# A change to a kernel

A Trainium2 kernel in raw Bass. Each change is traced through the code before it is run; then its result is given, and at the end why.

## The inputs

The reference program's inputs, by name, type and shape:

~~~text
x: float32 [6250, 128]
src: int32 [206250]
dst: int32 [206250]
L0_gnn_W1: float32 [128, 128]
L0_gnn_b1: float32 [128]
L0_gnn_W2: float32 [256, 128]
L0_gnn_b2: float32 [128]
L0_gnn_W3: float32 [128, 128]
L0_gnn_b3: float32 [128]
L1_gnn_we_dst: float32 [128]
L1_gnn_we_src: float32 [128]
L1_gnn_be: float32 []
L1_gnn_w_proj: float32 [128, 128]
L1_gnn_b_proj: float32 [128]
L1_gnn_w1: float32 [256, 128]
L1_gnn_b1: float32 [128]
L1_gnn_w2: float32 [128, 128]
L1_gnn_b2: float32 [128]
L1_gnn_gamma: float32 [128]
L1_gnn_beta: float32 [128]
~~~

## The kernel

This version passes the check below. Parts that the changes do not touch are left out, as marked.

~~~python
import concourse.bass as bass
from concourse import mybir
from contextlib import ExitStack
N = 6250
E = 206250
F = 128
T = 128
TILES = -(-E // T)
PASS = 52
PASSES = TILES // PASS
GT = 4
GROUPS = PASS // GT
SC = PASS // 2
HC = SC // 2
LD = HC
ROWS = 124
COLS = TILES // ROWS
CH = 512
CHUNKS = N // CH
SB = CH // 128
STEPS = CHUNKS + 1
BLOCKS = SB * STEPS
NP = BLOCKS * 128
LP, LR = divmod(N - CHUNKS * CH, SB)
EVEN, ODD = (STEPS + 1) // 2, STEPS // 2
RP = 125
TAB = 132
EPS = 1e-5
SLOPE = 0.01
NEG = -1.0e38
assert TILES == PASS * PASSES == ROWS * COLS and PASS == GT * GROUPS
assert CHUNKS % 2 == 0 and LP > 0 and LR > 0 and N % RP == 0
def build(nc, x, src, dst, W1, b1, W2, b2, W3, b3, we_dst, we_src, be, w_proj, b_proj,
          w1, bb1, w2, bb2, gamma, beta, out):
    fp32, bf16, i32 = mybir.dt.float32, mybir.dt.bfloat16, mybir.dt.int32
    ALU, ACT = mybir.AluOpType, mybir.ActivationFunctionType
    ds = bass.ds
    nc.disable_value_cache = True
    p_tab = nc.dram_tensor("p_tab", (NP, F), fp32, kind="Internal").ap()
    q_tab = nc.dram_tensor("q_tab", (NP, F), fp32, kind="Internal").ap()
    x1_tab = nc.dram_tensor("x1_tab", (NP, TAB), fp32, kind="Internal").ap()
    meta = nc.dram_tensor("meta", (4, TILES * T), bf16, kind="Internal").ap()
    ld_d = nc.dram_tensor("ld_d", (1, NP), fp32, kind="Internal").ap()
    den_d = nc.dram_tensor("den_d", (1, N), fp32, kind="Internal").ap()
    inv_d = nc.dram_tensor("inv_d", (1, N), fp32, kind="Internal").ap()
    cont_d = nc.dram_tensor("cont_d", (1, TILES), fp32, kind="Internal").ap()
    ctx = ExitStack()
    with ctx:
        def sb(name, shape, dt=fp32):
            return ctx.enter_context(nc.sbuf_tensor(name, shape, dt))
        def sem(name):
            return ctx.enter_context(nc.semaphore(name))
        ident, iota_n, ones = sb("ident", [128, 128]), sb("iota_n", [128, 128]), sb("ones", [128, 128])
        W1s, W2s, Wpq, W3s = sb("W1s", [128, 128]), sb("W2s", [128, 2, 128]), sb("Wpq", [128, 2, 128]), sb("W3s", [128, 128])
        wprojs, w1s, w2s = sb("wprojs", [128, 128]), sb("w1s", [128, 2, 128]), sb("w2s", [128, 128])
# ... lines 56 to 65 left out
        X = sb("X", [128, BLOCKS, TAB])
        accT = sb("accT", [128, NP])
        G = sb("G", [128, PASS, TAB])
        ZW = 21760
        Z = sb("Z", [128, ZW])
# ... lines 71 to 75 left out
        def z(shape, dt=fp32):
# ... lines 77 to 88 left out
            if len(shape) == 3:
                part = part.rearrange("p (a b c) -> p a b c", a=shape[0], b=shape[1])
            return part
        D = z([COLS, T + 2], i32)
        S0 = z([COLS, T], i32)
# ... lines 94 to 96 left out
        xTs = [z([CH]) for _ in range(2)]
        hTs = [z([CH]) for _ in range(2)]
        pqs = [z([SB, 256]) for _ in range(2)]
        top[0] = 0
        Pwin = z([PASS, 128])
        bc = z([2, PASS * T], bf16)
        SQ = [z([CH], bf16) for _ in range(3)]
        OH = [z([CH]) for _ in range(3)]
        M1 = [z([CH]) for _ in range(3)]
        S = [z([CH]) for _ in range(3)]
        STs = [z([CH]) for _ in range(3)]
        EOH = [z([GT, 128]) for _ in range(3)]
        top[0] = 0
        cacc = z([NP])
        H = cacc
        z2 = top[0]
        near = z([2, SC * T], bf16)
        SQ2 = z([HC * T], bf16)
        OH2 = [z([HC * T]) for _ in range(2)]
        EQ = [z([HC, 128]) for _ in range(2)]
        LWd = z([2, SC * SC])
        Gs = [z([128]) for _ in range(4)]
        LW = z([2, 128])
        mts = [z([3, T], bf16) for _ in range(2)]
        fw, bk, mM, low, lg = (z([T]) for _ in range(5))
        dif, exd = z([T + 1]), z([T + 1])
        top[0] = z2
        rec, Y, mn, mx, ex, ctxb, h1 = ([z([CH]) for _ in range(2)] for _ in range(7))
        outs = [z([SB, 128]) for _ in range(2)]
        inv = z([N])[0:1, :]
        dens = sb("dens", [128, N // RP])
        stg = [sb(f"stg{i}", [128, CH]) for i in range(2)]
        lrow = [EQ[p].rearrange("p a b -> p (a b)")[0:1, 0:CH] for p in range(2)]
        lprod = [EQ[p][:, SB:2 * SB, :] for p in range(2)]
        nrm = [OH2[p].rearrange("p (a b) -> p a b", a=HC)[:, 0:SB, :] for p in range(2)]
        run = sb("run", [128, 2, SC + 1])
        carry = sb("carry", [128, 1])
        evr = sb("evr", [128, 2, 2, SC])
        bank = [ctx.enter_context(nc.psum_tensor(f"bank{i}", [128, 512], fp32)) for i in range(8)]
        weights_in, x_in, lists_in, base_in, rows_in = (sem(n) for n in ("weights_in", "x_in", "lists_in", "base_in", "rows_in"))
        consts, pads, prep = sem("consts"), sem("pads"), sem("prep")
        x_st = [sem(f"x_st{i}") for i in range(2)]
        xt_tr, xt_cp, h_mm, h_ev, pq_mm, pq_ev = (sem(n) for n in ("xt_tr", "xt_cp", "h_mm", "h_ev", "pq_mm", "pq_ev"))
        pq_out = [sem(f"pq_out{i}") for i in range(2)]
        meta_out, cont_out, list_tr, list_ev = sem("meta_out"), sem("cont_out"), sem("list_tr"), sem("list_ev")
        idx_ok = sem("idx_ok")
        landed = [sem(f"landed{g}") for g in range(GROUPS)]
        win_in = [sem(f"win_in{g}") for g in range(GROUPS)]
        bc_in = [sem(f"bc_in{i}") for i in range(2)]
        dist_ok, oh_ok, x_mm, relu_ok, v_mm, scan_ok, s_tr, st_ok, eoh_ok, o_mm, acc_ok = (sem(n) for n in (
            "dist_ok", "oh_ok", "x_mm", "relu_ok", "v_mm", "scan_ok", "s_tr", "st_ok", "eoh_ok", "o_mm", "acc_ok"))
        n1_st, n1_tr, n1_add, n1_bn, stat_ok, sq_ok = (sem(n) for n in ("n1_st", "n1_tr", "n1_add", "n1_bn", "stat_ok", "sq_ok"))
        sc1_ok, nm_ok, lp_ok, ls_ok, cp_ok, n1_t2, x1t_ok, ld_mm, ldb_ok, tab_out = (sem(n) for n in (
            "sc1_ok", "nm_ok", "lp_ok", "ls_ok", "cp_ok", "n1_t2", "x1t_ok", "ld_mm", "ldb_ok", "tab_out"))
        cleared = sem("cleared")
        meta_in = [sem(f"meta_in{i}") for i in range(2)]
        rows_landed = [sem(f"rows_landed{i}") for i in range(2)]
        ld_put, lw_tr, lw_ok, near_in, lw_in = [sem(f"ld_put{i}") for i in range(2)], sem("lw_tr"), sem("lw_ok"), [sem(f"near_in{i}") for i in range(2)], [sem(f"lw_in{i}") for i in range(2)]
        sq2_a, oh2_ok, z_ld, z_mm, low_ok, lg_ok, sc_ok, last_tr, run_ok, run_tr, cr, dif_ok, exp_ok, ev_tr, ev_ok = (sem(n) for n in (
            "sq2_a", "oh2_ok", "z_ld", "z_mm", "low_ok", "lg_ok", "sc_ok", "last_tr", "run_ok", "run_tr", "cr", "dif_ok", "exp_ok", "ev_tr", "ev_ok"))
        eq_ok, gs_ok, t_mm, sum_ok = sem("eq_ok"), sem("gs_ok"), sem("t_mm"), sem("sum_ok")
        y_ok, c_mm, mm_ok, ex_ok, ctx_ok, h1_mm, h1_ok, h2_mm, h2_ok, bn_ok = (sem(n) for n in (
            "y_ok", "c_mm", "mm_ok", "ex_ok", "ctx_ok", "h1_mm", "h1_ok", "h2_mm", "h2_ok", "bn_ok"))
        aff_ok, n2_st, n2_tr, n2_add, n2_bn, stat2_ok, sq2_ok, sc2_ok, nm2_ok = (sem(n) for n in (
            "aff_ok", "n2_st", "n2_tr", "n2_add", "n2_bn", "stat2_ok", "sq2_ok", "sc2_ok", "nm2_ok"))
        den_out, den_in, inv_ok, inv_out, inv_in, rec_ok = (sem(n) for n in ("den_out", "den_in", "inv_ok", "inv_out", "inv_in", "rec_ok"))
        out_done = [sem(f"out_done{i}") for i in range(2)]
        turns = {e: sem(f"turns_{e}") for e in ("pool", "act", "dve", "dve_waits", "pe", "sp")}
        def after(eng, s, n):
            if not isinstance(n, int) or n > 0:
                eng.wait_ge(s, n)
        def settle(eng, name):
            eng.sem_inc(turns[name], 1)
        def over(eng, full, stages, width=None, tail=None):
            lag = max(k for k, _ in stages)
            first = 4
            def step(h, p, static):
                for k, f in stages:
                    if static and not 0 <= h - k <= full:
                        continue
                    f(h - k, (p - k) % 2, tail if static and h - k == full else width)
            for h in range(first):
                step(h, h % 2, True)
            assert lag <= first and full % 2 == 0
            with eng.Fori(first // 2, full // 2) as i:
                step(i * 2, 0, False)
                step(i * 2 + 1, 1, False)
            for h in range(full, full + 1 + lag):
                step(h, h % 2, True)
        def groups(eng, stages):
            def a_pass(i, upto=GROUPS):
                for g in range(upto):
                    for k, f in stages:
                        gg, ii = (g - k, i) if g >= k else (g - k + GROUPS, i - 1)
                        if isinstance(i, int) and (ii < 0 or ii >= PASSES):
                            continue
                        f(ii * GROUPS + gg, gg, ii)
            a_pass(0)
            with eng.Fori(1, PASSES) as i:
                a_pass(i)
            a_pass(PASSES, max(k for k, _ in stages))
        def bases(engine, t, n):
            _, got = nc.values_load_multi_w_load_instructions(base[0:1, ds(t, n)], engines=(engine,), min_val=0, max_val=NP - 128,
                                                             skip_runtime_bounds_check_because="a destination is a node, so below N")
            return got
        def step_of(h):
            return X[:, ds(h * SB, SB), 0:F]
        def block_of(h, b):
            return X[:, ds(h * SB + b, 1), 0:F].rearrange("p a b -> p (a b)")
        def in_order(a):
            return a.rearrange("f (q b) -> f q b", b=SB)
        def by_block(a):
            return a.rearrange("f (b q) -> f q b", b=SB)
        def used2(k, g):
            return k if g == 0 else k - 1
        def ring(g):
            return 2 if g == GROUPS - 1 else g % 2
        def stage(eng, unit, parity):
            def f(h, p, w):
                if p == parity:
                    after(eng, xt_tr, h - 1)
                    settle(eng, ("pool", "dve_waits")[parity])
                    unit.tensor_copy(stg[p][:, :].rearrange("p (b f) -> p b f", b=SB), step_of(h)).then_inc(x_st[p], 2)
            return f
        block = ctx.enter_context(nc.Block())
        @block.sync
        def _(sp):
# ... lines 224 to 231 left out
            def store_pq(h, p, w):
                sp.wait_ge(pq_ev, 2 * h + 2)
                settle(sp, "sp")
                for tab, o in ((p_tab, 0), (q_tab, 128)):
                    sp.dma_start(tab[ds(h * CH, CH), :].rearrange("(p b) f -> p b f", b=SB),
                                 pqs[p][:, :, o:o + 128]).then_inc(pq_out[p], 16)
# ... lines 238 to 251 left out
            def windows(i, g):
                at = bases(mybir.EngineType.SP, i * PASS + g * GT, GT)
                after(sp, x_mm, (i - 1) * GROUPS + g + 1)
                settle(sp, "sp")
                for j in range(GT):
                    sp.dma_start(Pwin[:, g * GT + j, :], p_tab[ds(at[j], 128), :]).then_inc(win_in[g], 16)
            def spread(i, half):
                a, b = ((0, 7), (7, GROUPS))[half]
                after(sp, scan_ok, (i - 1) * GROUPS + b)
                after(sp, dist_ok, (i - 1) * GROUPS + b)
                settle(sp, "sp")
                for k in range(2):
                    sp.dma_start(bc[:, k, a * CH:b * CH],
                                 meta[k:k + 1, ds(i * (PASS * T) + a * CH, (b - a) * CH)].broadcast_to([128, (b - a) * CH])).then_inc(bc_in[half], 16)
            def first_layer(i):
                spread(i, 0)
                for g in range(7):
                    windows(i, g)
                spread(i, 1)
                for g in range(7, GROUPS):
                    windows(i, g)
# ... lines 273 to 275 left out
            def store_tab(h, p, w):
                sp.wait_ge(cp_ok, h + 1)
                sp.wait_ge(ls_ok, h + 1)
                settle(sp, "sp")
                sp.dma_start(x1_tab[ds(h * CH, CH), :].rearrange("(p b) f -> p b f", b=SB), X[:, ds(h * SB, SB), :]).then_inc(tab_out, 16)
            def store_ld(h, p, w):
                sp.wait_ge(ldb_ok, h + 1)
                settle(sp, "sp")
                sp.dma_start(ld_d[:, ds(h * CH, CH)], lrow[p]).then_inc(ld_put[p], 16)
# ... lines 285 to 287 left out
            def load_group(i, s):
# ... lines 289 to 295 left out
                sp.dma_start(mts[s][0:SC], meta[1:4, ds(q * (SC * T), SC * T)].rearrange("k (t e) -> t k e", e=T)).then_inc(meta_in[s], 16)
                sp.dma_start(near[:, s, :], meta[0:1, ds(q * (SC * T), SC * T)].broadcast_to([128, SC * T])).then_inc(near_in[s], 16)
                for c in range(2):
                    at = bases(mybir.EngineType.SP, q * SC + c * HC, HC)
                    for j in range(HC):
                        sp.dma_start(LW[c * HC + j:c * HC + j + 1, s, :], ld_d[0:1, ds(at[j], 128)]).then_inc(lw_in[s], 16)
            for s in range(2):
                load_group(0, s)
            with sp.Fori(1, PASSES) as i:
                for s in range(2):
                    load_group(i, s)
            sp.wait_ge(sum_ok, TILES)
            sp.dma_start(den_d[:, :], cacc[127:128, 0:N]).then_inc(den_out, 16)
            sp.wait_ge(den_out, 16)
# ... lines 310 to 314 left out
            def store_out(h, p, w):
                sp.wait_ge(nm2_ok, h + 1)
                settle(sp, "sp")
                if w:
                    sp.dma_start(out[CHUNKS * CH:N - LR, :].rearrange("(p b) f -> p b f", b=SB), outs[p][0:LP]).then_inc(out_done[p], 16)
                    sp.dma_start(out[N - LR:N, :].rearrange("(p b) f -> p b f", b=LR), outs[p][LP:LP + 1, 0:LR, :]).then_inc(out_done[p], 16)
                else:
                    sp.dma_start(out[ds(h * CH, CH), :].rearrange("(p b) f -> p b f", b=SB), outs[p]).then_inc(out_done[p], 16)
# ... lines 323 to 326 left out
        def _(pool):
# ... lines 328 to 332 left out
            nc.gpsimd.memset(X[:, :, F:F + 1], 1.0).then_inc(pads, 1)
            nc.gpsimd.iota(iota_n[:, :], pattern=[[1, 128]], base=0, channel_multiplier=0, allow_small_or_imprecise_dtypes=True).then_inc(consts, 1)
            nc.gpsimd.iota(neg_p, pattern=[[0, 1]], base=0, channel_multiplier=-1, allow_small_or_imprecise_dtypes=True).then_inc(consts, 1)
            nc.gpsimd.memset(ones[:, :], 1.0).then_inc(consts, 1)
            nc.gpsimd.memset(eps[:, :], EPS).then_inc(consts, 1)
            nc.gpsimd.memset(run[:, :, :], NEG).then_inc(consts, 1)
# ... lines 339 to 345 left out
            pool.dma_start(D[0:1, 0, 1:T + 2], dst[0:T + 1].rearrange("(a n) -> a n", a=1)).then_inc(lists_in, 16)
            pool.dma_start(D[1:ROWS, 0, 0:T + 2], bass.AP(dst.tensor, T - 1, [[T, ROWS - 1], [1, T + 2]])).then_inc(lists_in, 16)
            pool.dma_start(D[0:ROWS, 1:COLS - 1, 0:T + 2], bass.AP(dst.tensor, whole - 1, [[T, ROWS], [whole, COLS - 2], [1, T + 2]])).then_inc(lists_in, 16)
            pool.dma_start(D[0:ROWS - 1, COLS - 1, 0:T + 2], bass.AP(dst.tensor, end - 1, [[T, ROWS - 1], [1, T + 2]])).then_inc(lists_in, 16)
            pool.dma_start(D[ROWS - 1:ROWS, COLS - 1, 0:E - (TILES - 1) * T + 1], dst[(TILES - 1) * T - 1:E].rearrange("(a n) -> a n", a=1)).then_inc(lists_in, 16)
            pool.dma_start(S0[0:ROWS, 0:COLS - 1, :], src[0:end].rearrange("(c p e) -> p c e", p=ROWS, e=T)).then_inc(lists_in, 16)
# ... lines 352 to 355 left out
            def indices(i, s, free):
                for f, n in free:
                    after(pool, f, n)
                settle(pool, "pool")
                nc.gpsimd.tensor_copy(idx[:, s * half:(s + 1) * half], srcT[:, ds(i * PASS + s * half, half)]).then_inc(idx_ok, 1)
            pool.wait_ge(x_in, 16 * (STEPS + 1))
            over(pool, CHUNKS, [(0, stage(pool, nc.gpsimd, 0))])
            pool.wait_ge(list_ev, 4)
            pool.wait_ge(pq_out[0], 32 * EVEN)
            pool.wait_ge(pq_out[1], 32 * ODD)
            def gather_q(i):
                indices(i, 0, [(landed[g], i * 64) for g in range(7)])
                pool.wait_ge(idx_ok, i * 2 + 1)
                for g in range(GROUPS):
                    if g == 6:
                        indices(i, 1, [(landed[u], i * 64) for u in range(7, GROUPS)] + [(landed[6], i * 64)])
                        pool.wait_ge(idx_ok, i * 2 + 2)
                    after(pool, x_mm, (i - 1) * GROUPS + g + 1)
                    settle(pool, "pool")
                    for j in range(g * GT, g * GT + GT):
                        pool.indirect_dma_start(G[:, j, 0:F], None, q_tab[:, :],
                                                bass.IndirectOffsetOnAxis(ap=idx[:, j:j + 1], axis=0)).then_inc(landed[g], 16)
# ... lines 378 to 383 left out
            def src_product(h, p, w):
                pool.wait_ge(nm_ok, h + 1)
                settle(pool, "pool")
                after(pool, ls_ok, h - 1)
                settle(pool, "pool")
                nc.gpsimd.tensor_tensor(lprod[p], nrm[p], wsrc_row[:, :].unsqueeze(1).broadcast_to([128, SB, F]), ALU.mult).then_inc(lp_ok, 1)
            pool.wait_ge(weights_in, 16 * 18)
            over(pool, CHUNKS, [(0, src_product)])
            for g in range(GROUPS):
                pool.wait_ge(landed[g], 64 * PASSES)
            pool.wait_ge(tab_out, 16 * STEPS)
            def gather_x1(i):
                for s in range(2):
                    indices(i, s, [(rows_landed[s], i * (16 * SC))])
                    pool.wait_ge(idx_ok, (i + PASSES) * 2 + s + 1)
                    for j in range(SC):
                        if j % HC == 0:
                            after(pool, gs_ok, (i - 1) * PASS + s * SC + j + HC)
                            after(pool, z_mm, i * 2 + s - 1)
                            settle(pool, "pool")
                        u = s * SC + j
                        pool.indirect_dma_start(G[:, u, :], None, x1_tab[:, :],
                                                bass.IndirectOffsetOnAxis(ap=idx[:, u:u + 1], axis=0)).then_inc(rows_landed[s], 16)
# ... lines 407 to 410 left out
        def _(act):
# ... lines 412 to 418 left out
            with nc.allow_non_contiguous_dma(reason="a few vectors"):
                for to, of in ((B1, b1), (B3, b3), (BB1, bb1), (BB2, bb2), (GAM, gamma),
                               (BET, beta), (WDST, we_dst)):
                    act.dma_start(to, of.rearrange("(n a) -> n a", a=1)).then_inc(weights_in, 16)
                act.dma_start(BE, be.rearrange("(n a) -> n a", a=1).broadcast_to([128, 1])).then_inc(weights_in, 16)
            act.wait_ge(weights_in, 16 * 18)
            act.wait_ge(consts, 7)
            def x_evac(h, p, w):
                act.wait_ge(xt_tr, h + 1)
                after(act, h_mm, h - 1)
                nc.scalar.copy(xTs[p], bank[p][:, :]).then_inc(xt_cp, 1)
            def h_evac(h, p, w):
                act.wait_ge(h_mm, h + 1)
                after(act, pq_mm, h - 1)
                nc.scalar.activation(hTs[p], bank[2 + p][:, :], ACT.Identity, bias=B1).then_inc(h_ev, 1)
            def keep_list(to, n):
                for c in range(0, COLS, 4):
                    w = min(4, COLS - c)
                    act.wait_ge(list_tr, n * COLS + c + w)
                    nc.scalar.copy(to[:, c * ROWS:(c + w) * ROWS], bank[6 + (n * 4 + c // 4) % 2][:, 0:w * ROWS]).then_inc(list_ev, 1)
# ... lines 439 to 442 left out
            def distance(k, g, i):
                act.wait_ge(bc_in[0 if g < 7 else 1], i * 32 + 32)
                after(act, oh_ok, k - 1)
                nc.scalar.activation(SQ[ring(g)], bc[:, 0, g * CH:(g + 1) * CH], ACT.Square, bias=neg_p).then_inc(dist_ok, 1)
            def one_hot(k, g, i):
                act.wait_ge(dist_ok, k + 1)
                after(act, x_mm, k - 1)
                nc.scalar.activation(OH[ring(g)], SQ[ring(g)], ACT.Relu, bias=ones[:, 0:1], scale=-1.0).then_inc(oh_ok, 1)
            def relu(k, g, i):
                act.wait_ge(x_mm, k + 1)
                after(act, v_mm, k - 1)
                nc.scalar.activation(M1[ring(g)], bank[g % 2][:, :], ACT.Relu).then_inc(relu_ok, 1)
            def evac(k, g, i):
                act.wait_ge(s_tr, k + 1)
                after(act, o_mm, k - 1)
                nc.scalar.copy(STs[ring(g)], bank[4 + g % 2][:, :]).then_inc(st_ok, 1)
            groups(act, [(0, distance), (1, relu), (0, one_hot), (4, evac)])
            act.wait_ge(acc_ok, TILES)
            def bias_relu(h, p, w):
                after(act, n1_tr, h - 1)
                settle(act, "act")
                nc.scalar.activation(by_block(stg[p][:, :]), in_order(accT[:, ds(h * CH, CH)]), ACT.Relu, bias=B3).then_inc(n1_st, 1)
# ... lines 465 to 467 left out
            def keep(h, p, w):
                act.wait_ge(nm_ok, h + 1)
                settle(act, "act")
                nc.scalar.copy(step_of(h), nrm[p]).then_inc(cp_ok, 1)
            def keep_t(h, p, w):
                act.wait_ge(n1_t2, h + 1)
                settle(act, "act")
                nc.scalar.copy(in_order(accT[:, ds(h * CH, CH)]), by_block(bank[2 + p][:, :])).then_inc(x1t_ok, 1)
            def keep_ld(h, p, w):
                act.wait_ge(ld_mm, h + 1)
                after(act, ld_put[p], (h - p) * 8)
                settle(act, "act")
                nc.scalar.activation(lrow[p], bank[4 + p][0:1, :], ACT.Identity, bias=BE[0:1, :]).then_inc(ldb_ok, 1)
            over(act, CHUNKS, [(0, keep), (0, keep_t), (1, keep_ld)])
            def near_square(q, s, c):
                i = 2 * q + c
                if c == 0:
                    act.wait_ge(near_in[s], (q - s) * 8 + 16)
                after(act, oh2_ok, i)
                nc.scalar.activation(SQ2, near[:, s, c * HC * T:(c + 1) * HC * T], ACT.Square, bias=neg_p).then_inc(sq2_a, 1)
            def near_hot(q, s, c):
                act.wait_ge(sq2_a, 2 * q + c + 1)
                after(act, z_ld, (q - 1) * SC + (c + 1) * HC)
                nc.scalar.activation(OH2[c], SQ2, ACT.Relu, bias=ones[:, 0:1], scale=-1.0).then_inc(oh2_ok, 1)
            def spread_windows(q, s):
                act.wait_ge(lw_tr, q + 1)
                after(act, z_ld, (q - 1) * SC)
                nc.scalar.copy(LWd[:, s, 0:SC * SC:SC + 1], bank[7][:, 64:64 + SC]).then_inc(lw_ok, 1)
            def weights(q, s, more):
# ... lines 497 to 508 left out
                after(act, gs_ok, (q - 1) * SC)
                nc.scalar.copy(evr[:, s], bank[7][:, 0:2 * SC].rearrange("p (a t) -> p a t", a=2)).then_inc(ev_ok, 1)
            def scale_rows(q, s, j):
                t = q * SC + j
                u = (s * SC + j) % 4
                if j == 0:
                    act.wait_ge(ev_ok, q + 1)
                after(act, t_mm, t - 3)
                nc.scalar.activation(Gs[u], G[:, s * SC + j, 1:F + 1], ACT.Copy, scale=evr[:, s, 0, j:j + 1]).then_inc(gs_ok, 1)
            def second(i, last=False):
                for s in range(2):
                    q = i * 2 + s
                    more = not (last and s == 1)
                    weights(q, s, more)
                    for j in range(SC):
                        scale_rows(q, s, j)
                        if more and j == SC // 5:
                            near_square(q + 1, 1 - s, 1)
                        if more and j == 2 * (SC // 5):
                            near_hot(q + 1, 1 - s, 1)
# ... lines 529 to 537 left out
            def spread_inv(c, p, w):
                act.wait_ge(c_mm, c + 1)
                after(act, y_ok, c - 1)
                nc.scalar.copy(rec[p][:, 0:w], bank[6 + p][:, 0:w]).then_inc(rec_ok, 1)
            def expo(c, p, w):
                act.wait_ge(mm_ok, c + 1)
                after(act, ctx_ok, c - 1)
                nc.scalar.activation(ex[p][:, 0:w], mn[p][:, 0:w], ACT.Exp).then_inc(ex_ok, 1)
            def relu1(c, p, w):
                act.wait_ge(h1_mm, c + 1)
                after(act, h2_mm, c - 1)
                nc.scalar.activation(h1[p][:, 0:w], bank[2 + p][:, 0:w], ACT.Relu, bias=BB1).then_inc(h1_ok, 1)
            def relu2(c, p, w):
                act.wait_ge(h2_mm, c + 1)
                settle(act, "act")
                nc.scalar.activation(H[:, ds(c * CH, w)], bank[4 + p][:, 0:w], ACT.Relu, bias=BB2).then_inc(h2_ok, 1)
# ... lines 554 to 557 left out
            def affine(h, p, w):
                after(act, n2_tr, h - 1)
                settle(act, "act")
                nc.scalar.activation(by_block(stg[p][:, :]), in_order(H[:, ds(h * CH, CH)]), ACT.Identity, bias=shf[:, :], scale=scl[:, :]).then_inc(n2_st, 1)
# ... lines 562 to 565 left out
        def _(pe):
            pe.wait_ge(consts, 7)
            def tr_x(h, p, w):
                pe.wait_ge(x_st[p], h - p + 2)
                after(pe, xt_cp, h - 1)
                for b in range(SB):
                    last = nc.tensor.transpose(bank[p][:, b * 128:(b + 1) * 128], stg[p][:, b * 128:(b + 1) * 128], ident[:, :])
                last.then_inc(xt_tr, 1)
            def mm_h(h, p, w):
                pe.wait_ge(xt_cp, h + 1)
                after(pe, h_ev, h - 1)
                nc.tensor.matmul(bank[2 + p][:, :], W1s[:, :], xTs[p], start=True, stop=True).then_inc(h_mm, 1)
            def mm_pq(h, p, w):
                pe.wait_ge(h_ev, h + 1)
                after(pe, pq_ev, 2 * h - 2)
                for b in range(SB):
                    last = nc.tensor.matmul(bank[4 + 2 * p + b // 2][:, b % 2 * 256:(b % 2 + 1) * 256], hTs[p][:, b * 128:(b + 1) * 128],
                                            Wpq[:, :, :].rearrange("k a n -> k (a n)"), start=True, stop=True)
                last.then_inc(pq_mm, 1)
            def tr_list(of, n, need):
                pe.wait_ge(prep, need)
                for c in range(COLS):
                    u = n * 4 + c // 4
                    if c % 4 == 0:
                        after(pe, list_ev, u - 1)
                    nc.tensor.transpose(bank[6 + u % 2][:, c % 4 * ROWS:(c % 4 + 1) * ROWS], of[0:ROWS, c, :],
                                        ident[0:ROWS, 0:ROWS]).then_inc(list_tr, 1)
            tr_list(srcF, 0, 1)
# ... lines 594 to 596 left out
            over(pe, CHUNKS, [(0, tr_x), (1, mm_h), (2, mm_pq)])
            pe.wait_ge(pq_ev, 2 * STEPS)
            tr_list(rel, 1, 3)
            tr_list(relend, 2, 6)
            def pre(k, g, i):
                pe.wait_ge(landed[g], i * 64 + 64)
                pe.wait_ge(win_in[g], i * 64 + 64)
                pe.wait_ge(oh_ok, k + 1)
                after(pe, relu_ok, used2(k, g))
                for j in range(GT):
                    o = bank[g % 2][:, j * 128:(j + 1) * 128]
                    nc.tensor.matmul(o, G[:, g * GT + j, 0:F], ident[:, :], start=True, stop=False)
                    last = nc.tensor.matmul(o, Pwin[:, g * GT + j, :], OH[ring(g)][:, j * 128:(j + 1) * 128], start=False, stop=True)
                last.then_inc(x_mm, 1)
            def mm3(k, g, i):
                pe.wait_ge(relu_ok, k + 1)
                after(pe, scan_ok, used2(k, g))
                nc.tensor.matmul(bank[2 + g % 2][:, :], W3s[:, :], M1[ring(g)], start=True, stop=True).then_inc(v_mm, 1)
            def tr_s(k, g, i):
                pe.wait_ge(scan_ok, k + 1)
                after(pe, st_ok, used2(k, g))
                for j in range(GT):
                    last = nc.tensor.transpose(bank[4 + g % 2][:, j * 128:(j + 1) * 128], S[ring(g)][:, j * 128:(j + 1) * 128], ident[:, :])
                last.then_inc(s_tr, 1)
            def pick(k, g, i):
                pe.wait_ge(st_ok, k + 1)
                pe.wait_ge(eoh_ok, k + 1)
                after(pe, acc_ok, used2(k, g) * GT)
                for j in range(GT):
                    last = nc.tensor.matmul(bank[6 + g % 2][:, j * 128:(j + 1) * 128], STs[ring(g)][:, j * 128:(j + 1) * 128],
                                            EOH[ring(g)][:, j, :], start=True, stop=True)
                last.then_inc(o_mm, 1)
            groups(pe, [(0, pre), (1, mm3), (3, tr_s), (5, pick)])
            def tr_1(h, p, w):
                pe.wait_ge(n1_st, h + 1)
                after(pe, n1_add, h - 1)
                for b in range(SB):
                    last = nc.tensor.transpose(bank[p][:, b * 128:(b + 1) * 128], stg[p][:, b * 128:(b + 1) * 128], ident[:, :])
                last.then_inc(n1_tr, 1)
            over(pe, CHUNKS, [(0, tr_1)])
            def tr_2(h, p, w):
                pe.wait_ge(nm_ok, h + 1)
                after(pe, x1t_ok, h - 1)
                for b in range(SB):
                    last = nc.tensor.transpose(bank[2 + p][:, b * 128:(b + 1) * 128], nrm[p][:, b, :], ident[:, :])
                last.then_inc(n1_t2, 1)
            def mm_ld(h, p, w):
                pe.wait_ge(x1t_ok, h + 1)
                after(pe, ldb_ok, h - 1)
                settle(pe, "pe")
                nc.tensor.matmul(bank[4 + p][0:1, :], WDST, accT[:, ds(h * CH, CH)], start=True, stop=True).then_inc(ld_mm, 1)
            over(pe, CHUNKS, [(0, tr_2), (1, mm_ld)])
            def tr_windows(q, s):
                pe.wait_ge(lw_in[s], (q - s) * (8 * SC) + 16 * SC)
                after(pe, lw_ok, q)
                settle(pe, "pe")
                nc.tensor.transpose(bank[7][:, 64:64 + SC], LW[0:SC, s, :], ident[0:SC, 0:SC]).then_inc(lw_tr, 1)
            def dst_logit(q, s, j):
                if j == 0:
                    pe.wait_ge(lw_ok, q + 1)
                    after(pe, dif_ok, q - 1)
                if j % HC == 0:
                    pe.wait_ge(oh2_ok, 2 * q + j // HC + 1)
                nc.tensor.matmul(bank[4 + s][0:SC, 0:T], LWd[:, s, j * SC:(j + 1) * SC], OH2[j // HC][:, j % HC * T:(j % HC + 1) * T],
                                 start=(j == 0), stop=False).then_inc(z_ld, 1)
            def softmax_mm(i, s, more):
                q = i * 2 + s
                pe.wait_ge(rows_landed[s], (i + 1) * (16 * SC))
                nc.tensor.matmul(bank[4 + s][0:SC, 0:T], G[:, s * SC:(s + 1) * SC, F + 1], ident[:, :], start=False, stop=True).then_inc(z_mm, 1)
                pe.wait_ge(sc_ok, 3 * q + 1)
                after(pe, run_ok, 2 * q)
                settle(pe, "pe")
                nc.tensor.matmul(bank[6][0:1, 0:SC], fw[0:SC, T - 1:T], ident[0:SC, 0:SC], start=True, stop=True).then_inc(last_tr, 1)
                pe.wait_ge(run_ok, 2 * q + 2)
                after(pe, cr, 3 * q)
                settle(pe, "pe")
                nc.tensor.matmul(bank[6][0:SC, 64:65], run[0:1, s, 0:SC], ones[0:1, 0:1], start=True, stop=True).then_inc(run_tr, 1)
                if more:
                    tr_windows(q + 1, 1 - s)
                pe.wait_ge(exp_ok, q + 1)
                after(pe, ev_ok, q)
                settle(pe, "pe")
                nc.tensor.transpose(bank[7][:, 0:SC], exd[0:SC, 0:T], ident[0:SC, 0:SC])
                nc.tensor.matmul(bank[7][:, SC:2 * SC], exd[0:SC, T:T + 1].broadcast_to([SC, 128]), ident[0:SC, 0:SC],
                                 start=True, stop=True).then_inc(ev_tr, 1)
            def sums(q, s, j):
                t = q * SC + j
                u = (s * SC + j) % 4
                pe.wait_ge(gs_ok, t + 1)
                if j % HC == 0:
                    pe.wait_ge(eq_ok, 2 * q + j // HC + 1)
                after(pe, sum_ok, t - 3)
                nc.tensor.matmul(bank[u][:, 0:128], Gs[u], EQ[j // HC][:, j % HC, :], start=True, stop=True).then_inc(t_mm, 1)
            def second(i, last=False):
                for s in range(2):
                    q = i * 2 + s
                    more = not (last and s == 1)
                    softmax_mm(i, s, more)
                    if more:
                        for j in range(3):
                            dst_logit(q + 1, 1 - s, j)
                    for j in range(SC):
                        sums(q, s, j)
                        if more and j >= 3:
                            dst_logit(q + 1, 1 - s, j)
            tr_windows(0, 0)
            for j in range(SC):
                dst_logit(0, 0, j)
            second(0)
            with pe.Fori(1, PASSES - 1) as i:
                second(i)
            second(PASSES - 1, last=True)
            def mm_c(c, p, w):
                after(pe, y_ok, c - 1)
                after(pe, rec_ok, c - 1)
                nc.tensor.matmul(bank[p][:, 0:w], wprojs[:, :], cacc[:, ds(c * CH, w)], start=True, stop=True)
                nc.tensor.matmul(bank[6 + p][:, 0:w], ones[0:1, :], inv[:, ds(c * CH, w)], start=True, stop=True).then_inc(c_mm, 1)
            def mm_h1(c, p, w):
                pe.wait_ge(ctx_ok, c + 1)
                after(pe, h1_ok, c - 1)
                nc.tensor.matmul(bank[2 + p][:, 0:w], w1s[:, 0, :], ctxb[p][:, 0:w], start=True, stop=False)
                nc.tensor.matmul(bank[2 + p][:, 0:w], w1s[:, 1, :], accT[:, ds(c * CH, w)], start=False, stop=True).then_inc(h1_mm, 1)
            def mm_h2(c, p, w):
                pe.wait_ge(h1_ok, c + 1)
                after(pe, h2_ok, c - 1)
                nc.tensor.matmul(bank[4 + p][:, 0:w], w2s[:, :], h1[p][:, 0:w], start=True, stop=True).then_inc(h2_mm, 1)
            pe.wait_ge(sum_ok, TILES)
            pe.wait_ge(inv_in, 16)
            over(pe, CHUNKS, [(0, mm_c), (2, mm_h1), (3, mm_h2)], width=CH, tail=N - CHUNKS * CH)
            def tr_3(h, p, w):
                pe.wait_ge(n2_st, h + 1)
                after(pe, n2_add, h - 1)
                for b in range(SB):
                    last = nc.tensor.transpose(bank[p][:, b * 128:(b + 1) * 128], stg[p][:, b * 128:(b + 1) * 128], ident[:, :])
                last.then_inc(n2_tr, 1)
            over(pe, CHUNKS, [(0, tr_3)])
        @block.vector
        def _(dve):
            v = nc.vector
            done = [0]
            def chain(ins):
                done[0] += 1
                ins.then_inc(turns["dve"], 1)
                dve.wait_ge(turns["dve"], done[0])
            R = slice(0, ROWS)
# ... lines 742 to 748 left out
            def ev_pq(h, p, w):
                dve.wait_ge(pq_mm, h + 1)
                after(dve, pq_out[p], (h - p) * 16)
                for c in range(2):
                    v.tensor_tensor(pqs[p][:, 2 * c:2 * c + 2, :], bank[4 + 2 * p + c][:, :].rearrange("p (b n) -> p b n", b=2),
                                    brow[:, :, :].rearrange("p a n -> p (a n)").unsqueeze(1).broadcast_to([128, 2, 256]), ALU.add).then_inc(pq_ev, 1)
            dve.wait_ge(x_in, 16 * (STEPS + 1))
            over(dve, CHUNKS, [(0, stage(dve, v, 1)), (3, ev_pq)])
            here, before, next_ = D[R, :, 1:T + 1], D[R, :, 0:T], D[R, :, 2:T + 2]
            v.tensor_tensor(rel[R], here, D[R, :, 1:2].broadcast_to([ROWS, COLS, T]), ALU.subtract).then_inc(prep, 1)
            chain(v.tensor_tensor(flag[R], here, before, ALU.not_equal))
            dve.wait_ge(prep, 3)
            v.tensor_copy(metaS[R, 0], rel[R])
            v.tensor_scalar(metaS[R, 3], rel[R], 0.0, NEG, ALU.not_equal, ALU.mult)
            chain(v.tensor_scalar(metaS[R, 1], flag[R], NEG, None, ALU.mult))
            chain(v.tensor_scalar(contS[R, :], rel[R, :, T - 1:T].rearrange("p c e -> p (c e)"), 0.0, None, ALU.not_equal))
            v.scalar_tensor_tensor(out=contS[R, :], in0=contS[R, :], scalar=NEG, in1=metaS[R, 1, :, 0:1].rearrange("p c e -> p (c e)"),
                                   op0=ALU.mult, op1=ALU.add).then_inc(prep, 1)
            chain(v.tensor_tensor(flag[R], next_, here, ALU.not_equal))
            v.tensor_scalar(metaS[R, 2], flag[R], NEG, None, ALU.mult).then_inc(prep, 1)
            chain(v.scalar_tensor_tensor(out=relend[R], in0=rel[R], scalar=1.0, in1=flag[R], op0=ALU.add, op1=ALU.mult))
            chain(v.tensor_scalar(relend[R], relend[R], -1.0, None, ALU.add))
            v.engine_nop().then_inc(prep, 2)
            dve.wait_ge(list_ev, 12)
# ... lines 773 to 776 left out
            def scan(k, g, i):
                dve.wait_ge(v_mm, k + 1)
                after(dve, s_tr, k - 1)
                after(dve, scan_ok, k)
                first = isinstance(k, int) and k == 0
                v.tensor_tensor_scan(out=S[ring(g)], data0=bc[:, 1, g * CH:(g + 1) * CH], data1=bank[2 + g % 2][:, :],
                                     initial=NEG if first else S[ring((g - 1) % GROUPS)][:, CH - 1:CH], op0=ALU.add, op1=ALU.max).then_inc(scan_ok, 1)
            def ends(k, g, i):
                after(dve, o_mm, k - 1)
                v.tensor_tensor(EOH[ring(g)], iota_n[:, :].unsqueeze(1).broadcast_to([128, GT, 128]),
                                endT[:, ds(k * GT, GT)].unsqueeze(2).broadcast_to([128, GT, 128]), ALU.is_equal).then_inc(eoh_ok, 1)
            def add_up(j):
                def f(k, g, i):
                    if j == 0:
                        at[0] = bases(mybir.EngineType.DVE, k * GT, GT)
                    win = accT[:, ds(at[0][j], 128)]
                    if j == 0:
                        dve.wait_ge(o_mm, k + 1)
                    after(dve, acc_ok, k * GT + j)
                    v.tensor_tensor(win, win, bank[6 + g % 2][:, j * 128:(j + 1) * 128], ALU.add).then_inc(acc_ok, 1)
                return f
            groups(dve, [(6, add_up(0)), (2, scan), (6, add_up(1)), (4, ends), (6, add_up(2)), (6, add_up(3))])
            def add_to_x(sem_tr, sem_add):
                def f(h, p, w):
                    dve.wait_ge(sem_tr, h + 1)
                    xs = step_of(h)
                    v.tensor_tensor(xs, xs, bank[p][:, :].rearrange("p (b f) -> p b f", b=SB), ALU.add).then_inc(sem_add, 1)
                return f
            def row_stats(sem_add, sem_bn):
                def f(h, p, w):
                    dve.wait_ge(sem_add, h + 1)
                    settle(dve, "dve_waits")
                    for b in range(SB):
                        v.bn_stats(stats[:, ds(h * SB + b, 1), :].rearrange("p a b -> p (a b)"), block_of(h, b)).then_inc(sem_bn, 1)
                return f
            def moments(sem_bn, ready):
                dve.wait_ge(sem_bn, BLOCKS)
                me, ve, mo, vo = (stats[:, :, k] for k in (1, 2, 4, 5))
                chain(v.tensor_tensor(tmp[:, :], me, mo, ALU.subtract))
                chain(v.tensor_tensor(mean[:, :], me, mo, ALU.add))
                chain(v.tensor_tensor(var[:, :], ve, vo, ALU.add))
                chain(v.tensor_tensor(tmp[:, :], tmp[:, :], tmp[:, :], ALU.mult))
                chain(v.tensor_scalar(mean[:, :], mean[:, :], 0.5, None, ALU.mult))
                chain(v.tensor_scalar(tmp[:, :], tmp[:, :], 0.25, None, ALU.mult))
                v.scalar_tensor_tensor(out=var[:, :], in0=var[:, :], scalar=1.0 / F, in1=tmp[:, :], op0=ALU.mult, op1=ALU.add).then_inc(ready, 1)
            def scales(sq):
                dve.wait_ge(sq, 1)
                chain(v.reciprocal(rstd[:, :], tmp[:, :]))
                chain(v.scalar_tensor_tensor(out=nmr[:, :], in0=mean[:, :], scalar=-1.0, in1=rstd[:, :], op0=ALU.mult, op1=ALU.mult))
            dve.wait_ge(x_in, 16 * (STEPS + 1))
            over(dve, CHUNKS, [(0, add_to_x(n1_tr, n1_add)), (1, row_stats(n1_add, n1_bn))])
            moments(n1_bn, stat_ok)
            scales(sq_ok)
            def scale_step(done, scaled):
                def f(h, p, w):
                    after(dve, done, h - 1)
                    v.tensor_tensor(stg[p][:, :].rearrange("p (b f) -> p b f", b=SB), step_of(h),
                                    rstd[:, ds(h * SB, SB)].unsqueeze(2).broadcast_to([128, SB, F]), ALU.mult).then_inc(scaled, 1)
                return f
            def shifted(p, h, to):
                return v.tensor_tensor(to, stg[p][:, :].rearrange("p (b f) -> p b f", b=SB),
                                       nmr[:, ds(h * SB, SB)].unsqueeze(2).broadcast_to([128, SB, F]), ALU.add)
            def shift_step(h, p, w):
                dve.wait_ge(sc1_ok, h + 1)
                after(dve, cp_ok, h - 1)
                after(dve, n1_t2, h - 1)
                after(dve, lp_ok, h - 1)
                shifted(p, h, nrm[p]).then_inc(nm_ok, 1)
            def src_logit(h, p, w):
                dve.wait_ge(lp_ok, h + 1)
                v.tensor_reduce(out=X[:, ds(h * SB, SB), F + 1:F + 2].rearrange("p a b -> p (a b)"), in_=lprod[p],
                                axis=mybir.AxisListType.X, op=ALU.add).then_inc(ls_ok, 1)
            over(dve, CHUNKS, [(0, scale_step(nm_ok, sc1_ok)), (1, shift_step), (3, src_logit)])
            def softmax(i, s):
                q = i * 2 + s
                logits = bank[4 + s][0:SC, 0:T]
                starts, finishes, others = (mts[s][0:SC, k, :] for k in range(3))
                dve.wait_ge(low_ok, q + 1)
                after(dve, dif_ok, q)
                v.tensor_tensor(lg[0:SC, :], logits, low[0:SC, :], ALU.max).then_inc(lg_ok, 1)
                dve.wait_ge(lg_ok, q + 1)
                dve.wait_ge(meta_in[s], i * 16 + 16)
                after(dve, last_tr, q)
                v.tensor_tensor_scan(out=fw[0:SC, :], data0=starts, data1=lg[0:SC, :], initial=NEG, op0=ALU.add, op1=ALU.max).then_inc(sc_ok, 1)
                v.tensor_tensor_scan(out=bk[0:SC, ::-1], data0=finishes[:, ::-1], data1=lg[0:SC, ::-1], initial=NEG, op0=ALU.add, op1=ALU.max).then_inc(sc_ok, 1)
                after(dve, run_tr, q - 1)
                v.tensor_copy(run[0:1, s, 0:1], run[0:1, 1 - s, SC:SC + 1]).then_inc(run_ok, 1)
                dve.wait_ge(last_tr, q + 1)
                dve.wait_ge(run_ok, 2 * q + 1)
                v.tensor_tensor_scan(out=run[0:1, s, 1:SC + 1], data0=cont[:, ds(q * SC, SC)], data1=bank[6][0:1, 0:SC],
                                     initial=run[0:1, s, 0:1], op0=ALU.add, op1=ALU.max).then_inc(run_ok, 1)
                dve.wait_ge(sc_ok, 3 * q + 2)
                v.tensor_tensor(mM[0:SC, :], fw[0:SC, :], bk[0:SC, :], ALU.max).then_inc(sc_ok, 1)
                dve.wait_ge(run_tr, q + 1)
                v.tensor_tensor(carry[0:SC, :], bank[6][0:SC, 64:65], starts[:, 0:1], ALU.add).then_inc(cr, 1)
                dve.wait_ge(cr, 3 * q + 1)
                dve.wait_ge(sc_ok, 3 * q + 3)
                v.scalar_tensor_tensor(out=mM[0:SC, :], in0=others, scalar=carry[0:SC, :], in1=mM[0:SC, :], op0=ALU.add, op1=ALU.max).then_inc(cr, 1)
                dve.wait_ge(cr, 3 * q + 2)
                after(dve, exp_ok, q)
                v.tensor_tensor(dif[0:SC, T:T + 1], carry[0:SC, :], mM[0:SC, 0:1], ALU.subtract).then_inc(cr, 1)
                dve.wait_ge(cr, 3 * q + 3)
                v.tensor_tensor(dif[0:SC, 0:T], lg[0:SC, :], mM[0:SC, :], ALU.subtract).then_inc(dif_ok, 1)
            def columns(q, c):
                after(dve, t_mm, (q - 1) * SC + (c + 1) * HC)
                v.tensor_tensor(EQ[c], iota_n[:, :].unsqueeze(1).broadcast_to([128, HC, 128]),
                                relT[:, ds(q * SC + c * HC, HC)].unsqueeze(2).broadcast_to([128, HC, 128]), ALU.is_equal).then_inc(eq_ok, 1)
            def sum_up(q, s, j, at):
                t = q * SC + j
                win = cacc[:, ds(at[j % LD], 128)]
                dve.wait_ge(t_mm, t + 1)
                after(dve, sum_ok, t)
                v.scalar_tensor_tensor(out=win, in0=win, scalar=evr[:, s, 1, j:j + 1], in1=bank[(s * SC + j) % 4][:, 0:128],
                                       op0=ALU.mult, op1=ALU.add).then_inc(sum_ok, 1)
            def second(i):
                for s in range(2):
                    q = i * 2 + s
                    softmax(i, s)
                    columns(q, 0)
                    for j in range(SC):
                        if j % LD == 0:
                            here = bases(mybir.EngineType.DVE, q * SC + j, LD)
                        sum_up(q, s, j, here)
                        if j == 1:
                            columns(q, 1)
            dve.wait_ge(ls_ok, STEPS)
            dve.wait_ge(cleared, 2)
            second(0)
            with dve.Fori(1, PASSES) as i:
                second(i)
            def ratio(c, p, w):
                dve.wait_ge(c_mm, c + 1)
                dve.wait_ge(rec_ok, c + 1)
                after(dve, mm_ok, c - 1)
                v.tensor_tensor(Y[p][:, 0:w], bank[p][:, 0:w], rec[p][:, 0:w], ALU.mult).then_inc(y_ok, 1)
            def signs(c, p, w):
                dve.wait_ge(y_ok, c + 1)
                after(dve, ctx_ok, c - 1)
                v.tensor_scalar(mx[p][:, 0:w], Y[p][:, 0:w], 0.0, None, ALU.max)
                v.tensor_scalar(mn[p][:, 0:w], Y[p][:, 0:w], 0.0, None, ALU.min).then_inc(mm_ok, 1)
            def elu(c, p, w):
                dve.wait_ge(ex_ok, c + 1)
                dve.wait_ge(mm_ok, c + 1)
                after(dve, h1_mm, c - 1)
                v.scalar_tensor_tensor(out=ctxb[p][:, 0:w], in0=ex[p][:, 0:w], scalar=-1.0, in1=mx[p][:, 0:w], op0=ALU.add, op1=ALU.add).then_inc(ctx_ok, 1)
            def col_stats(c, p, w):
                dve.wait_ge(h2_ok, c + 1)
                settle(dve, "dve_waits")
                v.bn_stats(bnst[:, ds(c, 1), :].rearrange("p a b -> p (a b)"), H[:, ds(c * CH, w)]).then_inc(bn_ok, 1)
            dve.wait_ge(den_in, 16)
            v.reciprocal(dens[0:RP, :], dens[0:RP, :]).then_inc(inv_ok, 1)
            over(dve, CHUNKS, [(0, ratio), (0, signs), (1, elu), (4, col_stats)], width=CH, tail=N - CHUNKS * CH)
            dve.wait_ge(bn_ok, CHUNKS + 1)
            v.bn_aggr(bnmv[:, :], bnst[:, :, :].rearrange("p a b -> p (a b)")).then_inc(aff_ok, 2)
            dve.wait_ge(aff_ok, 3)
            v.reciprocal(scl[:, :], scl[:, :]).then_inc(aff_ok, 1)
            dve.wait_ge(aff_ok, 4)
            v.tensor_tensor(scl[:, :], scl[:, :], GAM, ALU.mult).then_inc(aff_ok, 1)
            dve.wait_ge(aff_ok, 5)
            v.scalar_tensor_tensor(out=shf[:, :], in0=bnmv[:, 0:1], scalar=-1.0, in1=scl[:, :], op0=ALU.mult, op1=ALU.mult).then_inc(aff_ok, 1)
            dve.wait_ge(aff_ok, 6)
            v.tensor_tensor(shf[:, :], shf[:, :], BET, ALU.add).then_inc(aff_ok, 1)
            over(dve, CHUNKS, [(0, add_to_x(n2_tr, n2_add)), (1, row_stats(n2_add, n2_bn))])
            moments(n2_bn, stat2_ok)
            scales(sq2_ok)
            def finish(h, p, w):
                dve.wait_ge(sc2_ok, h + 1)
                after(dve, out_done[p], (h - p) * 8)
                shifted(p, h, outs[p]).then_inc(nm2_ok, 1)
            over(dve, CHUNKS, [(0, scale_step(nm2_ok, sc2_ok)), (1, finish)])
_INS = ['x', 'src', 'dst', 'L0_gnn_W1', 'L0_gnn_b1', 'L0_gnn_W2', 'L0_gnn_b2', 'L0_gnn_W3', 'L0_gnn_b3',
        'L1_gnn_we_dst', 'L1_gnn_we_src', 'L1_gnn_be', 'L1_gnn_w_proj', 'L1_gnn_b_proj', 'L1_gnn_w1', 'L1_gnn_b1',
        'L1_gnn_w2', 'L1_gnn_b2', 'L1_gnn_gamma', 'L1_gnn_beta']
def kernel(**inputs):
# ... lines 951 to 956 left out
    for name in _INS:
        a = _np.ascontiguousarray(inputs[name])
        arrays[f"in_{name}"] = a
        args.append(nc.dram_tensor(f"in_{name}", a.shape, _mybir.dt.from_np(a.dtype), kind="ExternalInput").ap())
    args.append(nc.dram_tensor("out_0", (N, F), _mybir.dt.float32, kind="ExternalOutput").ap())
    build(nc, *args)
    r = _run(nc, [arrays], core_ids=[0])
    return r.results[0]["out_0"]
~~~

## The check

Each version is built for the chip and then run in the instruction-level simulator with its race detector on. The run must end, and the outputs must be finite and agree with the reference within bounds. A version can fail by a data race, a semaphore race, a deadlock, NaN or inf, wrong values, a read of memory that it has not written, or a refusal by the build. The simulator fills memory that was never written with NaN and refuses most reads of bytes that still belong to an earlier tile.

## Change 1, to the kernel above

~~~diff
--- before.py
+++ after.py
@@ -133,6 +133,10 @@
         carry = sb("carry", [128, 1])
         evr = sb("evr", [128, 2, 2, SC])
         bank = [ctx.enter_context(nc.psum_tensor(f"bank{i}", [128, 512], fp32)) for i in range(8)]
+        iota_p = bank[3][:, 0:128]
+        def sum_bank(s, j):
+            u = s * HC + j // 2
+            return bank[u % 2][:, j % 2 * 128:(j % 2 + 1) * 128]
         weights_in, x_in, lists_in, base_in, rows_in = (sem(n) for n in ("weights_in", "x_in", "lists_in", "base_in", "rows_in"))
         consts, pads, prep = sem("consts"), sem("pads"), sem("prep")
         x_st = [sem(f"x_st{i}") for i in range(2)]
@@ -154,7 +158,7 @@
         ld_put, lw_tr, lw_ok, near_in, lw_in = [sem(f"ld_put{i}") for i in range(2)], sem("lw_tr"), sem("lw_ok"), [sem(f"near_in{i}") for i in range(2)], [sem(f"lw_in{i}") for i in range(2)]
         sq2_a, oh2_ok, z_ld, z_mm, low_ok, lg_ok, sc_ok, last_tr, run_ok, run_tr, cr, dif_ok, exp_ok, ev_tr, ev_ok = (sem(n) for n in (
             "sq2_a", "oh2_ok", "z_ld", "z_mm", "low_ok", "lg_ok", "sc_ok", "last_tr", "run_ok", "run_tr", "cr", "dif_ok", "exp_ok", "ev_tr", "ev_ok"))
-        eq_ok, gs_ok, t_mm, sum_ok = sem("eq_ok"), sem("gs_ok"), sem("t_mm"), sem("sum_ok")
+        eq_ok, gs_ok, t_mm, sum_ok, iota_ok = sem("eq_ok"), sem("gs_ok"), sem("t_mm"), sem("sum_ok"), sem("iota_ok")
         y_ok, c_mm, mm_ok, ex_ok, ctx_ok, h1_mm, h1_ok, h2_mm, h2_ok, bn_ok = (sem(n) for n in (
             "y_ok", "c_mm", "mm_ok", "ex_ok", "ctx_ok", "h1_mm", "h1_ok", "h2_mm", "h2_ok", "bn_ok"))
         aff_ok, n2_st, n2_tr, n2_add, n2_bn, stat2_ok, sq2_ok, sc2_ok, nm2_ok = (sem(n) for n in (
@@ -682,11 +686,12 @@
             def sums(q, s, j):
                 t = q * SC + j
                 u = (s * SC + j) % 4
+                if j % 2 == 0:
+                    after(pe, sum_ok, t - 2)
                 pe.wait_ge(gs_ok, t + 1)
                 if j % HC == 0:
                     pe.wait_ge(eq_ok, 2 * q + j // HC + 1)
-                after(pe, sum_ok, t - 3)
-                nc.tensor.matmul(bank[u][:, 0:128], Gs[u], EQ[j // HC][:, j % HC, :], start=True, stop=True).then_inc(t_mm, 1)
+                nc.tensor.matmul(sum_bank(s, j), Gs[u], EQ[j // HC][:, j % HC, :], start=True, stop=True).then_inc(t_mm, 1)
             def second(i, last=False):
                 for s in range(2):
                     q = i * 2 + s
@@ -699,6 +704,8 @@
                         sums(q, s, j)
                         if more and j >= 3:
                             dst_logit(q + 1, 1 - s, j)
+            pe.wait_ge(x1t_ok, STEPS)
+            nc.tensor.matmul(iota_p, ones[0:1, :], iota_n[0:1, :], start=True, stop=True).then_inc(iota_ok, 1)
             tr_windows(0, 0)
             for j in range(SC):
                 dst_logit(0, 0, j)
@@ -879,14 +886,15 @@
                 v.tensor_tensor(dif[0:SC, 0:T], lg[0:SC, :], mM[0:SC, :], ALU.subtract).then_inc(dif_ok, 1)
             def columns(q, c):
                 after(dve, t_mm, (q - 1) * SC + (c + 1) * HC)
-                v.tensor_tensor(EQ[c], iota_n[:, :].unsqueeze(1).broadcast_to([128, HC, 128]),
+                v.tensor_tensor(EQ[c], iota_p.unsqueeze(1).broadcast_to([128, HC, 128]),
                                 relT[:, ds(q * SC + c * HC, HC)].unsqueeze(2).broadcast_to([128, HC, 128]), ALU.is_equal).then_inc(eq_ok, 1)
             def sum_up(q, s, j, at):
                 t = q * SC + j
                 win = cacc[:, ds(at[j % LD], 128)]
-                dve.wait_ge(t_mm, t + 1)
+                if j % 2 == 0:
+                    dve.wait_ge(t_mm, t + 2)
                 after(dve, sum_ok, t)
-                v.scalar_tensor_tensor(out=win, in0=win, scalar=evr[:, s, 1, j:j + 1], in1=bank[(s * SC + j) % 4][:, 0:128],
+                v.scalar_tensor_tensor(out=win, in0=win, scalar=evr[:, s, 1, j:j + 1], in1=sum_bank(s, j),
                                        op0=ALU.mult, op1=ALU.add).then_inc(sum_ok, 1)
             def second(i):
                 for s in range(2):
@@ -901,6 +909,7 @@
                             columns(q, 1)
             dve.wait_ge(ls_ok, STEPS)
             dve.wait_ge(cleared, 2)
+            dve.wait_ge(iota_ok, 1)
             second(0)
             with dve.Fori(1, PASSES) as i:
                 second(i)
~~~

### Trace

1. The hunks, in order.
 - Names: `iota_p = bank[3][:, 0:128]`, and `sum_bank(s, j)`, which picks bank 0 or 1, columns 0:128 or 128:256.
 - Semaphore `iota_ok` is added.
 - PE `sums`: the output moves from `bank[u][:, 0:128]`, u in 0..3, to `sum_bank`. The wait `sum_ok >= t - 3` per tile becomes `sum_ok >= t - 2` at even j.
 - PE, before `tr_windows(0, 0)`: a wait on `x1t_ok` and a matmul into `iota_p`.
 - DVE `columns`: in0 becomes `iota_p`.
 - DVE `sum_up`: `t_mm >= t + 2` at even j only, and in1 becomes `sum_bank(s, j)`.
 - DVE: `wait_ge(iota_ok, 1)` before `second(0)`.

2. Constants. TILES = 1612, PASS = 52, PASSES = 31, SC = 26, HC = LD = 13, CHUNKS = 12, STEPS = 13. SC is even, so t = q*26 + j has the parity of j, and pairs never straddle a half pass.

3. Bank rotation: do consecutive pairs always alternate, across both s and the pass boundary? For s=0, j=0,1 gives u=0, bank 0; j=2,3 gives bank 1; j=24,25 gives u=12, bank 0. For s=1, j=0,1 gives u=13, bank 1; j=24,25 gives u=25, bank 1. The next pass starts at u=0, bank 0. The sequence alternates without a break, so `u = s * HC + j // 2` holds.

4. Can PE overwrite a sum still unread? Pair (t, t+1) reuses the bank of pair (t-4, t-3). Those are read once sum_ok reaches t-2, which is what `after(pe, sum_ok, t - 2)` asks. First trips: t=0 gives -2 and t=2 gives 0, both no wait, for banks 0 and 1 fresh. t=4 waits for 2, so tiles 0 and 1 are read. At q=1, j=0, t=26 waits for 24, covering tiles 22 and 23 in bank 1 (u=11), the bank that u=13 takes. At q=2, t=52 waits for 50, covering tiles 48, 49 (s=1, j=22,23, u=24, bank 0). The last pair, t=1610, waits for 1608, covering 1606 and 1607. The odd tile writes the same bank under the same wait.

5. Bank collision between the PE write and the DVE read. The Trainium skill's PSUM page says two engines on one bank and quadrant collide even at disjoint columns, so the two halves of one bank are the danger. DVE reads tile t (even) only after `dve.wait_ge(t_mm, t + 2)`, when both matmuls of the pair have completed. The odd read follows on the same queue with `after(dve, sum_ok, t)`. PE meanwhile may write the other bank, and returns to this one only at t+4, which waits for sum_ok >= t+2. No overlap. The increments are attached to the matmuls, and matmuls complete in program order.

6. Does the second half's `start=True` spoil the first half? It clears the bank's written bits, not its data, and each half is a complete one-matmul group with `stop=True`. Nothing later accumulates onto the first half. The data stays readable.

7. Deadlock from DVE waiting one tile ahead. sum_up(q, 0) needs sums(q, 1), which needs gs_ok t+1. ACT's scale_rows for tile t asks `t_mm >= t - 3`, four Gs slots, so tile 1 of the pair needs no sum of the same pair. EQ: sum_up(12) needs sums(13), which needs eq_ok 2q+2 from `columns(q, 1)`. DVE issued that after sum_up at j=1, eleven tiles before. Its own need is t_mm >= q*26, already past. sum_up(14) needs sums(15), behind dst_logit(q+1, 13), which needs the second half of OH2. ACT produces that after scale_rows j=10, and scale_rows 10 needs only t_mm to tile 6. The final half pass has sum_up(24) waiting for t_mm = 1612, which sums(25) supplies. PE at t=1610 needs only sum_ok 1608, so DVE is not asked for anything beyond its own progress.

8. PE order inside `second`. softmax_mm(q) waits on DVE's softmax(q), which DVE reaches after sum_up(q-1, 25). That needs only sums(q-1, 25), already issued by PE. The part of ACT's `weights` at lines 497 to 508 is left out, and none of its waits is changed by the diff. No cycle appears in the printed lines.

9. Who writes `iota_p` before the first read? The matmul of `ones[0:1, :]` (K=1, M=128) by `iota_n[0:1, :]` (N=128) gives out[p, n] = n on all 128 partitions, 512 bytes in one bank, `start=True`. Both sources are Pool writes behind PE's `pe.wait_ge(consts, 7)`. Values 0..127 times 1.0 are exact in one product. DVE waits `iota_ok` 1 before `second(0)`, which holds the first `columns`.

10. Is bank 3 free at that matmul? Its last user was `tr_2` at odd h, read by ACT `keep_t` with x1t_ok. `over` runs h = 0..12, so x1t_ok ends at 13 = STEPS, and `pe.wait_ge(x1t_ok, STEPS)` covers every read. The count is reachable: `mm_ld` for h=12 already waited for 13. DVE's new wait holds back nothing that PE needs there, because `keep_t` depends on nm_ok, which DVE issued earlier.

11. Does anything touch bank 3 while `columns` reads it over 31 passes? Printed attention accesses are banks 0 and 1 (sums), 4 and 5 (logits), 6 (last and run), 7 (windows and exponents). The old sums rotated through banks 0 to 3, and the new `sum_bank` never gives 3. The next writer is `mm_h1` at odd c, after `pe.wait_ge(sum_ok, TILES)`. The last `columns` read precedes eq_ok 2q+2, which PE waited on in `sums`. Closed.

12. First use of banks 0 and 1 in attention. Their previous reads were DVE `add_to_x` of the first norm. PE's first sum waits gs_ok 1, which follows gathered rows, which follow `tab_out` and `cp_ok`, all behind the norm on DVE. Later `mm_c` takes banks 0 and 1 after sum_ok = 1612. Both ordered.

13. Operand rules. `columns` now has one PSUM tensor and one SBUF tensor; `sum_up` has one PSUM tensor (in1) with in0 and the scalar in SBUF. The limit is one PSUM tensor input per VectorE instruction, so both hold. Everything is fp32 and starts at quadrant 0. Reading stride 0 in the broadcast dim leaves dim 0 stepping partitions.

14. The other `columns` hazards: EQ[c] is still freed by t_mm (q-1)*26 + (c+1)*13. Gs reuse and the `sum_ok` chain on overlapping `cacc` windows remain. `iota_ok` has one increment and one wait. Semaphores total about 145, of the 256 on the core, of which some are reserved.

15. Weighing. The riskiest new access is the DVE read of one half of a bank whose other half PE fills. `dve.wait_ge(t_mm, t + 2)` together with `after(pe, sum_ok, t - 2)` closes it. The persistent iota in bank 3 is closed by `x1t_ok` before and `iota_ok` after. No fault was met; the forecast is a pass, with the left-out lines as the remaining doubt.

Verdict before the run: it passes the check (chance of passing: 93 in 100).

### Result

The version passed the check. It also gave the right result on a Trainium2 chip.

## Why change 1 passed

A near version failed with a data race:

~~~text
PsumBankConflict: PSUM bank conflict (core 0): PE WRITE(bank7) and the earlier DVE WRITE(bank7) both use PSUM bank 7, partitions 0-31, and nothing orders them: the earlier instruction is DVE instruction #2580 and engine PE is only synchronized with DVE instructions through #2579.
Prior Instruction I-12170 : DVE TensorCopy out=[dt.float32@bank7_set+256:[[512, 128], [1, 128]]] in=[dt.float32@iota_n_set:[[128, 128], [1, 128]]]  update:S[turns_dve]++1
[cut]
~~~

From that version to this one (the hunks that bear on the fault; one other is left out):

~~~diff
--- before.py
+++ after.py
@@ -134,5 +134,8 @@
         evr = sb("evr", [128, 2, 2, SC])
         bank = [ctx.enter_context(nc.psum_tensor(f"bank{i}", [128, 512], fp32)) for i in range(8)]
-        iota_p = bank[7][:, 256:384]
+        iota_p = bank[3][:, 0:128]
+        def sum_bank(s, j):
+            u = s * HC + j // 2
+            return bank[u % 2][:, j % 2 * 128:(j % 2 + 1) * 128]
         weights_in, x_in, lists_in, base_in, rows_in = (sem(n) for n in ("weights_in", "x_in", "lists_in", "base_in", "rows_in"))
         consts, pads, prep = sem("consts"), sem("pads"), sem("prep")
@@ -684,9 +687,10 @@
                 t = q * SC + j
                 u = (s * SC + j) % 4
+                if j % 2 == 0:
+                    after(pe, sum_ok, t - 2)
                 pe.wait_ge(gs_ok, t + 1)
                 if j % HC == 0:
                     pe.wait_ge(eq_ok, 2 * q + j // HC + 1)
-                after(pe, sum_ok, t - 3)
-                nc.tensor.matmul(bank[u][:, 0:128], Gs[u], EQ[j // HC][:, j % HC, :], start=True, stop=True).then_inc(t_mm, 1)
+                nc.tensor.matmul(sum_bank(s, j), Gs[u], EQ[j // HC][:, j % HC, :], start=True, stop=True).then_inc(t_mm, 1)
             def second(i, last=False):
                 for s in range(2):
@@ -701,4 +705,6 @@
                         if more and j >= 3:
                             dst_logit(q + 1, 1 - s, j)
+            pe.wait_ge(x1t_ok, STEPS)
+            nc.tensor.matmul(iota_p, ones[0:1, :], iota_n[0:1, :], start=True, stop=True).then_inc(iota_ok, 1)
             tr_windows(0, 0)
             for j in range(SC):
@@ -886,7 +892,8 @@
                 t = q * SC + j
                 win = cacc[:, ds(at[j % LD], 128)]
-                dve.wait_ge(t_mm, t + 1)
+                if j % 2 == 0:
+                    dve.wait_ge(t_mm, t + 2)
                 after(dve, sum_ok, t)
-                v.scalar_tensor_tensor(out=win, in0=win, scalar=evr[:, s, 1, j:j + 1], in1=bank[(s * SC + j) % 4][:, 0:128],
+                v.scalar_tensor_tensor(out=win, in0=win, scalar=evr[:, s, 1, j:j + 1], in1=sum_bank(s, j),
                                        op0=ALU.mult, op1=ALU.add).then_inc(sum_ok, 1)
             def second(i):
@@ -901,7 +908,7 @@
                         if j == 1:
                             columns(q, 1)
-            chain(v.tensor_copy(iota_p, iota_n[:, :]))
             dve.wait_ge(ls_ok, STEPS)
             dve.wait_ge(cleared, 2)
+            dve.wait_ge(iota_ok, 1)
             second(0)
             with dve.Fori(1, PASSES) as i:
~~~

`columns` now reads `iota_p` from PSUM in every half pass, so no other engine may touch that bank meanwhile. The rule comes from the message and the Trainium skill's PSUM page: two engines on one bank and quadrant need an order even at disjoint columns.

In the near version `iota_p` was `bank[7][:, 256:384]`, filled by `chain(v.tensor_copy(iota_p, iota_n[:, :]))`. PE also writes bank 7. The message names the DVE TensorCopy, instruction #2580, while PE was synchronized only through #2579. The PE write is likely `tr_windows(0, 0)`, whose printed waits are on `lw_in` and, later, `lw_ok`. `chain` makes only DVE wait. Repeated `columns` reads beside PE's bank 7 writes would likely have been the next conflict (not run).

Here `iota_p = bank[3][:, 0:128]`, and `sum_bank` confines the sums to banks 0 and 1, so no printed attention access uses bank 3 otherwise. PE fills it after `pe.wait_ge(x1t_ok, STEPS)`, and DVE reads after `dve.wait_ge(iota_ok, 1)`.

Sharing a bank between two sums is kept safe by `dve.wait_ge(t_mm, t + 2)` and `after(pe, sum_ok, t - 2)`. At t = 4 PE reuses bank 0 only once tiles 0 and 1 are read.

The trace in hindsight. The forecast was right. Steps 9 to 11 decided it for the constant in bank 3, and steps 3 to 5 for the paired sums. Recounted: tiles 22 and 23 lie in bank 1 (u = 11), tiles 48 and 49 in bank 0 (u = 24), and t = 1610 waits for 1608. 

Step 8 rested partly on the left-out lines of `weights`. Step 11 covered only printed accesses, and the "Everything is fp32" of step 13 includes `relT`, whose definition is not printed. The simulator pass settles the doubt about a cycle or a hidden user of bank 3 for that run. The separate chip run gave the right result.

To carry over. When a constant that one engine reads throughout a loop moves into PSUM, list every access of its whole bank by other engines, not only of its columns, and order the fill before the first read. When two outputs share a bank and quadrant and both are written before either is read, check that the reader waits for both and that the writer waits for both reads before reuse.
